# Attention phase rescheduled: layer norm for the next batch spread over two heads, per-step order on the scalar and vector engines rearranged, softmax normalisation split between two engines

A Trainium2 kernel in raw Bass, reviewed for correctness before it was run.

## The reference

~~~python
import numpy as np
import jax
import jax.numpy as jnp
def _softmax(x, axis=-1):
    return jax.nn.softmax(x, axis=axis)
def _gelu(x):
    return jax.nn.gelu(x, approximate=True)
def _silu(x):
    return jax.nn.silu(x)
def _sigmoid(x):
    return jax.nn.sigmoid(x)
def _layernorm(x, axis=-1, eps=1e-05):
    m = jnp.mean(x, axis=axis, keepdims=True)
    v = jnp.var(x, axis=axis, keepdims=True)
    return (x - m) / jnp.sqrt(v + eps)
def _scatter_add(tgt, idx, src, axis=0):
    return tgt.at[idx].add(src)
def _segment_sum(src, seg, n):
    return jax.ops.segment_sum(src, seg, n)
kernel_name = 'mk_adaln_d1_jaxref_r2_9c056e'
def setup_inputs(seed: int=0):
    np.random.seed(seed)
    _w = jnp.asarray
    def _L0_attn_setup():
        import jax, jax.numpy as jnp
        import numpy as np
        B, T, DM = (2, 1024, 512)
        DH = 128
        NH = DM // DH
        ROTARY_BASE = 10000.0
        def fractional_rope(x, base):
            dh = x.shape[-1]
            rot, skip = jnp.split(x, 2, axis=-1)
            width = rot.shape[-1]
            half = width // 2
            t = rot.shape[-2]
            positions = jnp.arange(t)[:, None]
            dims = jnp.arange(half)
            ang_freqs = jnp.power(base, -dims / half)[None, :]
            radians = positions * ang_freqs
            cos = jnp.cos(radians).astype(x.dtype)
            sin = jnp.sin(radians).astype(x.dtype)
            even, odd = jnp.split(rot, 2, axis=-1)
            r_even = even * cos - odd * sin
            r_odd = even * sin + odd * cos
            return jnp.concatenate([r_even, r_odd, skip], axis=-1)
        key = jax.random.key(seed)
        ks = jax.random.split(key, 5)
        scale = (1.0 / DM) ** 0.5
        x = jax.random.normal(ks[0], (B, T, DM), dtype=jnp.float32)
        wq = jax.random.normal(ks[1], (NH, DM, DH), dtype=jnp.float32) * scale
        wk = jax.random.normal(ks[2], (NH, DM, DH), dtype=jnp.float32) * scale
        wv = jax.random.normal(ks[3], (NH, DM, DH), dtype=jnp.float32) * scale
        wo = jax.random.normal(ks[4], (NH * DH, DM), dtype=jnp.float32) * (1.0 / (NH * DH)) ** 0.5
        return {'x': x, 'wq': wq, 'wk': wk, 'wv': wv, 'wo': wo}
    _L0_attn_in = _L0_attn_setup()
    def _L0_ffn_setup():
        import jax, jax.numpy as jnp
        import numpy as np
        HIDDEN = 512
        INTER = 2048
        key = jax.random.key(seed)
        k1, k2, k3, k4, k5 = jax.random.split(key, 5)
        hidden_states = jax.random.normal(k1, (4, 1024, HIDDEN), dtype=jnp.float32)
        W1 = jax.random.normal(k2, (HIDDEN, INTER), dtype=jnp.float32) * (1.0 / np.sqrt(HIDDEN))
        b1 = jax.random.normal(k3, (INTER,), dtype=jnp.float32) * 0.02
        W2 = jax.random.normal(k4, (INTER, HIDDEN), dtype=jnp.float32) * (1.0 / np.sqrt(INTER))
        b2 = jax.random.normal(k5, (HIDDEN,), dtype=jnp.float32) * 0.02
        return {'hidden_states': hidden_states, 'W1': W1, 'b1': b1, 'W2': W2, 'b2': b2}
    _L0_ffn_in = _L0_ffn_setup()
    _L0_c = _w((lambda *s: np.random.randn(*s).astype(np.float32) * 0.05)(8, 512))
    _L0_wmod = _w((lambda *s: np.random.randn(*s).astype(np.float32) * 0.05)(512, 6 * 512) * 512 ** (-0.5))
    _d = {'L0_attn_x': _L0_attn_in['x'], 'L0_attn_wq': _L0_attn_in['wq'], 'L0_attn_wk': _L0_attn_in['wk'], 'L0_attn_wv': _L0_attn_in['wv'], 'L0_attn_wo': _L0_attn_in['wo'], 'L0_ffn_W1': _L0_ffn_in['W1'], 'L0_ffn_b1': _L0_ffn_in['b1'], 'L0_ffn_W2': _L0_ffn_in['W2'], 'L0_ffn_b2': _L0_ffn_in['b2'], 'L0_c': _L0_c, 'L0_wmod': _L0_wmod}
    _x0 = _d['L0_attn_x']
    _d['L0_attn_x'] = jax.random.normal(jax.random.fold_in(jax.random.key(seed), 1), (8, 1024, 512), dtype=_x0.dtype)
    del _x0
    return _d
def reference(L0_attn_x, L0_attn_wq, L0_attn_wk, L0_attn_wv, L0_attn_wo, L0_ffn_W1, L0_ffn_b1, L0_ffn_W2, L0_ffn_b2, L0_c, L0_wmod):
    def _L0_attn_ref(x, wq, wk, wv, wo):
        import jax, jax.numpy as jnp
        import numpy as np
        B, T, DM = (2, 1024, 512)
        DH = 128
        NH = DM // DH
        ROTARY_BASE = 10000.0
        def fractional_rope(x, base):
            dh = x.shape[-1]
            rot, skip = jnp.split(x, 2, axis=-1)
            width = rot.shape[-1]
            half = width // 2
            t = rot.shape[-2]
            positions = jnp.arange(t)[:, None]
            dims = jnp.arange(half)
            ang_freqs = jnp.power(base, -dims / half)[None, :]
            radians = positions * ang_freqs
            cos = jnp.cos(radians).astype(x.dtype)
            sin = jnp.sin(radians).astype(x.dtype)
            even, odd = jnp.split(rot, 2, axis=-1)
            r_even = even * cos - odd * sin
            r_odd = even * sin + odd * cos
            return jnp.concatenate([r_even, r_odd, skip], axis=-1)
        b, t, dm = x.shape
        q = jnp.einsum('btd,hdk->bhtk', x, wq)
        k = jnp.einsum('btd,hdk->bhtk', x, wk)
        v = jnp.einsum('btd,hdk->bhtk', x, wv)
        q = fractional_rope(q, ROTARY_BASE)
        k = fractional_rope(k, ROTARY_BASE)
        inv_sqrt_dh = DH ** (-0.5)
        q = q * inv_sqrt_dh
        k = k * inv_sqrt_dh
        s = jnp.einsum('bhik,bhjk->bhij', q, k)
        i = jnp.arange(t)[:, None]
        j = jnp.arange(t)[None, :]
        mask = jnp.less(i, j).astype(s.dtype)
        s = s - 1e+30 * mask
        p = jax.nn.softmax(s, axis=-1)
        o = jnp.einsum('bhij,bhjv->bihv', p, v)
        o = jnp.reshape(o, (b, t, NH * DH))
        return jnp.einsum('bto,od->btd', o, wo)
    def _L0_ffn_ref(hidden_states, W1, b1, W2, b2):
        import jax, jax.numpy as jnp
        import numpy as np
        HIDDEN = 512
        INTER = 2048
        h = jax.nn.relu(jnp.einsum('bsh,hi->bsi', hidden_states, W1) + b1)
        return jnp.einsum('bsi,ih->bsh', h, W2) + b2
    x = L0_attn_x
    mod = (_silu(L0_c) @ L0_wmod).reshape(L0_c.shape[0], 6, 1, -1)
    sa, ca, ga, sb, cb, gb = (mod[:, 0], mod[:, 1], mod[:, 2], mod[:, 3], mod[:, 4], mod[:, 5])
    ga = (2 * (ga >= 0) - 1) * jnp.maximum(jnp.abs(ga), 0.25)
    gb = (2 * (gb >= 0) - 1) * jnp.maximum(jnp.abs(gb), 0.25)
    h = _layernorm(x, axis=-1) * (1 + ca) + sa
    x = x + ga * _L0_attn_ref(h, L0_attn_wq, L0_attn_wk, L0_attn_wv, L0_attn_wo)
    h = _layernorm(x, axis=-1) * (1 + cb) + sb
    x = x + gb * _L0_ffn_ref(h, L0_ffn_W1, L0_ffn_b1, L0_ffn_W2, L0_ffn_b2)
    return x
_drawn_inputs = setup_inputs
def setup_inputs(seed=0):
    import zlib
    import numpy as np
    out = dict(_drawn_inputs(seed))
    spreads = {}
    factors = {'L0_attn_wq': 8.0, 'L0_attn_wk': 8.0, 'L0_ffn_b1': 8.0, 'L0_ffn_b2': 8.0}
    for name, (base, spread) in spreads.items():
        noise = np.random.default_rng([zlib.crc32(name.encode()), seed]).standard_normal(out[name].shape)
        drawn = base * np.exp(spread * noise) if base else spread * noise
        out[name] = jnp.asarray(drawn.astype(out[name].dtype))
    for name, factor in factors.items():
        out[name] = (out[name] * factor).astype(out[name].dtype)
    return out
~~~

## The kernel before

This version passed the check below.

Parts that the change does not touch are left out, as marked.

~~~python
from contextlib import ExitStack
import numpy as np
import concourse.bass as bass
from concourse import mybir
F32 = mybir.dt.float32
F32R = mybir.dt.float32r
BF16 = mybir.dt.bfloat16
ALU = mybir.AluOpType
ACT = mybir.ActivationFunctionType
AX = mybir.AxisListType
P = 128
B, T, D = 8, 1024, 512
H, DH = 4, 128
INTER = 2048
KB = D // P
NT = T // P
IB = INTER // P
ROT = DH // 2
HALF = ROT // 2
QKV = 3 * DH
EPS = 1e-5
GATE_MIN = 0.25
MASKED = -1e30
STEPS = H * NT
CHUNKS = NT + NT // 2
GT = 4
GROUPS = NT // GT
SA, CA, GA, SB, CB, GB, B2G = range(7)
WO_STEP = [2, 3, 4, 6, 7, 8, 10, 11]
LN_STEP = STEPS - NT - 1
TAIL_STEPS = 14
def p_column(i):
    return P * (i * (i + 1) // 2)
def chunks_of(i):
    return [2 * i, 2 * i + 1] if i < NT // 2 else [NT // 2 + i]
class Step:
    def __init__(self, b, k, kind):
        self.b, self.k, self.kind = b, k, kind
        self.h, self.i = divmod(k, NT)
        self.n = b * STEPS + k
        self.scores = kind != "tail"
        self.project = self.has_project(k)
        self.turn = k == 0 and kind != "tail" or k > 0 and self.has_project(k - 1)
        self.out = [j for j, s in enumerate(WO_STEP) if s == k] if kind != "first" else []
    def has_project(self, k):
        return self.kind in ("first", "middle") or (self.kind == "last" and k < STEPS - NT)
    def has_chunk(self, s):
        if s < 0:
            return not (self.kind == "first" and self.h == 0)
        if s < NT:
            return not (self.kind == "first" and self.h == 0)
        return self.kind != "tail"
    def chunk_count(self, s):
        return self.b * (H * CHUNKS) + self.h * CHUNKS + s + 1 - NT
    def chunk(self, s):
        if s < 0:
            return 0, GT - 1, (self.h + 1) % 2
        if s < NT:
            return 1, s, (self.h + 1) % 2
        return 0, s - NT, self.h % 2
    def ln(self, step):
        t = self.k - LN_STEP - step
        return t if self.kind in ("first", "middle") and 0 <= t < NT else None
def batch_rows(engine, body):
    body(0, "first", STEPS)
    with engine.Fori(1, B - 1) as b:
        body(b, "middle", STEPS)
    body(B - 1, "last", STEPS)
    body(B, "tail", TAIL_STEPS)
def wait_alone(engine, semaphore, value, passed, at_least):
    value = value if isinstance(value, int) else engine.to_reg(value)
    engine.wait_ge(passed, at_least)
    engine.wait_ge(semaphore, value)
def prepare(nc, t, mod_table, w):
    with ExitStack() as ctx:
        def sb(name, shape, dt=F32):
            return ctx.enter_context(nc.sbuf_tensor(name, shape, dt))
        def sem(name):
            return ctx.enter_context(nc.semaphore(name))
# ... lines 80 to 91 left out
        acc = [ctx.enter_context(nc.psum_tensor(f"mod_acc{r}", [P, D], F32)) for r in range(6)]
# ... lines 93 to 121 left out
        def _(act):
            for j in range(4):
                if j >= 2:
                    act.wait_ge(split, 2 * (j - 1))
                for kb in range(KB):
                    if j < 3:
                        src = sources[j][:, kb * P:(kb + 1) * P, :].rearrange("h p k -> p h k")
                        act.dma_start(stage[:, j % 2, kb, :, :], src).then_inc(stage_in[j % 2], 16)
                    else:
                        act.dma_start(stage[:, 1, kb, :, :].rearrange("p h k -> p (h k)"),
                                      t["wo"][kb * P:(kb + 1) * P, :]).then_inc(stage_in[1], 16)
# ... lines 133 to 136 left out
        def _(dve):
# ... lines 138 to 142 left out
            def weights(j):
                dve.wait_ge(stage_in[j % 2], 16 * KB * (j // 2 + 1))
                for kb in range(KB):
                    src = stage[:, j % 2, kb, :, :]
                    if j < 3:
                        hi = w["wqkv_hi"][:, kb, :, j * DH:(j + 1) * DH]
                        lo = w["wqkv_lo"][:, kb, :, j * DH:(j + 1) * DH]
                    else:
                        hi = w["wo_hi"][:, kb, :].rearrange("p (h k) -> p h k", h=H)
                        lo = w["wo_lo"][:, kb, :].rearrange("p (h k) -> p h k", h=H)
                    f = 1.0 / DH if j == 0 else 1.0
                    if f == 1.0:
                        link(dve.tensor_copy(hi, src))
# ... lines 156 to 165 left out
            link(dve.reciprocal(r_cols[:], d_cols[:]))
            dve.tensor_tensor(silu[:], c_cols[:], r_cols[:], ALU.mult).then_inc(silu_done, 1)
            for j in range(4):
                weights(j)
# ... lines 170 to 172 left out
            for r in (CA, CB):
                dve.tensor_scalar(rows[:, r, :], acc[r][0:B, :], 1.0, None, ALU.add)
            for j, r in enumerate((GA, GB)):
                dve.tensor_scalar(mag[:, j, :], acc[r][0:B, :], -1.0, None, ALU.mult)
                link(dve.tensor_scalar(sign[:, j, :], acc[r][0:B, :], 0.0, 2.0, ALU.is_ge, ALU.mult))
                link(dve.tensor_tensor(mag[:, j, :], acc[r][0:B, :], mag[:, j, :], ALU.max))
                link(dve.tensor_scalar(mag[:, j, :], mag[:, j, :], GATE_MIN, None, ALU.max))
                link(dve.scalar_tensor_tensor(out=rows[:, r, :], in0=sign[:, j, :], scalar=-1.0,
                                              in1=mag[:, j, :], op0=ALU.add, op1=ALU.mult))
            dve.tensor_tensor(rows[:, B2G, :], rows[:, GB, :], b2_rows[:], ALU.mult).then_inc(rows_done, 1)
        @block.tensor
        def _(pe):
# ... lines 185 to 191 left out
def attention(nc, t, mod_table, x1, w):
    x_tiles = t["x"].rearrange("b (i p) d -> b i p d", p=P)
    x1_tiles = x1.rearrange("b (i p) d -> b i p d", p=P)
    with ExitStack() as ctx:
        def sb(name, shape, dt=F32):
            return ctx.enter_context(nc.sbuf_tensor(name, shape, dt))
        def psum(name, shape):
            return ctx.enter_context(nc.psum_tensor(name, shape, F32))
        def sem(name):
            return ctx.enter_context(nc.semaphore(name))
        def pair(name, shape):
            return sb(name + "_hi", shape, F32R), sb(name + "_lo", shape, F32R)
        wqkv_hi, wqkv_lo, wo_hi, wo_lo = w["wqkv_hi"], w["wqkv_lo"], w["wo_hi"], w["wo_lo"]
        ident = w["ident"]
# ... lines 206 to 210 left out
        oT_tile_hi, oT_tile_lo = pair("oT_tile", [P, H, P])
        probs = sb("probs", [P, p_column(NT)])
        oT = sb("oT", [P, H, T])
        x_ln = sb("x_ln", [P, 2, D])
# ... lines 215 to 227 left out
        row_sum = sb("row_sum", [P, NT])
        inv_sum = sb("inv_sum", [P, NT])
        s_ps = psum("scores_ps", [P, T])
        qkv_ps = psum("qkv_ps", [P, 512])
# ... lines 232 to 249 left out
        v_lo_done = sem("v_lo_done")
        max_done = sem("max_done")
        inv_done = sem("inv_done")
        qk_lo_done = sem("qk_lo_done")
        pT_lo_done = sem("pT_lo_done")
        hT_lo_done = sem("hT_lo_done")
        bn_done = sem("bn_done")
        mv_done = sem("mean_var_done")
        scaled = sem("x_scaled")
        normed = sem("x_normed")
        gated_done = sem("gated_done")
        half_set = sem("minus_half_set")
        rotated = sem("rotated")
        v_hi_done = sem("v_hi_done")
        probs_done = sem("probs_normalised")
        eps_done = sem("eps_added")
        rstd_done = sem("rstd_done")
        oT_hi_done = sem("oT_tile_hi_done")
        oT_lo_done = sem("oT_tile_lo_done")
        x1_done = sem("x1_done")
        x_ln_in = [sem(f"x_ln{j}_loaded") for j in range(2)]
        x_res_in = [sem(f"x_res{j}_loaded") for j in range(2)]
        x1_out = [sem(f"x1_{j}_stored") for j in range(2)]
        ln_rows_in = sem("ln_rows_loaded")
        ga_in = sem("ga_loaded")
        block = ctx.enter_context(nc.Block())
        @block.sync
        def _(sp):
            def load_ln(b, i):
                if not (isinstance(b, int) and b == 0 and i < 2):
                    sp.wait_ge(ln_turned, b * NT + i - 1)
# ... lines 281 to 298 left out
            for i in range(NT):
                load_ln(0, i)
            def body(b, kind, steps):
                for k in range(steps):
                    st = Step(b, k, kind)
                    if k == 1 and kind in ("first", "middle"):
                        load_ln_rows(b + 1)
                    for j in [j for j, s in enumerate(WO_STEP) if kind != "first" and s + 1 == k]:
                        store(b - 1, j)
                        if j + 2 < NT:
                            load_res(b - 1, j + 2)
                    if k == WO_STEP[-1] + 2 and kind != "tail":
                        load_ga(b)
                        load_res(b, 0)
                        load_res(b, 1)
                    t_ln = st.ln(-1)
                    if t_ln is not None:
                        load_ln(b + 1, t_ln)
            batch_rows(sp, body)
            for j in range(2):
                sp.wait_ge(x1_out[j], 16 * B * NT // 2)
        @block.tensor
        def _(pe):
            def three(out, a_hi, a_lo, b_hi, b_lo, start, stop):
                pe.matmul(out, a_hi, b_hi, start=start, stop=False)
                pe.matmul(out, a_hi, b_lo, start=False, stop=False)
                return pe.matmul(out, a_lo, b_hi, start=False, stop=stop)
            def project(b, h, i, kbs):
                if kbs[0] == 0:
                    pe.wait_ge(hT_lo_done, b * NT + i + 1)
                    if not (isinstance(b, int) and b == 0 and h == 0 and i == 0):
                        pe.wait_ge(nat_copied, b * STEPS + h * NT + i)
                cols = slice(i * P, (i + 1) * P)
                for kb in kbs:
                    ins = three(qkv_ps[:, 0:QKV], hT_hi[:, kb, cols], hT_lo[:, kb, cols],
                                wqkv_hi[:, kb, h, :], wqkv_lo[:, kb, h, :], kb == 0, kb == KB - 1)
                if kbs[-1] == KB - 1:
                    ins.then_inc(qkv_done, 1)
            def turn(n, i):
                pe.wait_ge(rotated, n + 1)
                if not (isinstance(n, int) and n == 0):
                    pe.wait_ge(qk_lo_done, n)
                pe.transpose(turn_ps[:, 0:P], nat[:, i % 2, 0:DH], ident[:])
                pe.transpose(turn_ps[:, P:2 * P], nat[:, i % 2, DH:2 * DH], ident[:]).then_inc(turned, 1)
            def scores(st):
                i, par = st.i, st.h % 2
                pe.wait_ge(qk_lo_done, st.n + 1)
                if not (st.kind == "first" and st.k == 0):
                    pe.wait_ge(exp_done, st.n)
                q_cols = slice(i * P, (i + 1) * P)
                for c in range(0, (i + 1) * P, 512):
                    end = min((i + 1) * P, c + 512)
                    diagonal = end == (i + 1) * P
                    ins = three(s_ps[:, c:end], qT_hi[:, q_cols], qT_lo[:, q_cols],
                                kT_hi[:, par, c:end], kT_lo[:, par, c:end], True, not diagonal)
                    if diagonal:
                        ins = pe.matmul(s_ps[:, i * P:end], w["ident16"][:], w["mask16"][:],
                                        start=False, stop=True)
                ins.then_inc(scores_done, 1)
            def slot(st, s):
                if s < CHUNKS and st.has_chunk(s):
                    group, j, _ = st.chunk(s)
                    last = GT * group + GT - 1
                    head = st.b * STEPS + (st.h - (1 if group == 1 else 0)) * NT
                    pe.wait_ge(probs_done, head + last + 1)
                    count = st.chunk_count(s)
                    if not (st.kind == "first" and st.h == 0 and s < NT + 2):
                        pe.wait_ge(pT_lo_done, count - 2)
                    for i in range(max(j, GT * group), GT * group + GT):
                        c = p_column(i) + j * P
                        o = (i - GT * group) * P
                        ins = pe.transpose(pT_ps[s % 2][:, o:o + P], probs[:, c:c + P], ident[:])
                    ins.then_inc(pT_done, 1)
                if st.has_chunk(s - 1):
                    group, j, par = st.chunk(s - 1)
                    pe.wait_ge(pT_lo_done, st.chunk_count(s - 1))
                    if j == 0 and not (st.kind == "first" and st.h == 0):
                        before = st.b * (2 * H) + 2 * st.h + (0 if group == 0 else -1)
                        pe.wait_ge(oT_done, before)
                    c0 = max(0, j - GT * group) * P
                    buf = (s - 1) % 2
                    three(o_ps[:, c0:], v_hi[:, par, j, :], v_lo[:, par, j, :],
                          pT_hi[:, buf, c0:], pT_lo[:, buf, c0:], j == 0,
                          j == GT * group + GT - 1).then_inc(pv_done, 1)
            def turn_ln(b, i):
                pe.wait_ge(normed, b * NT + i + 1)
# ... lines 385 to 391 left out
            def output(b, i):
                pe.wait_ge(oT_lo_done, b * NT + i + 1)
                if i == 0:
                    if not (isinstance(b, int) and b == B - 1):
                        pe.wait_ge(hT_lo_done, (b + 2) * NT)
                else:
                    pe.wait_ge(gated_done, b * NT + i)
                for h in range(H):
# ... lines 400 to 402 left out
            for i in range(NT):
# ... lines 404 to 406 left out
                if i > 1:
                    turn(i - 2, i - 2)
            project(0, 0, NT - 1, range(KB))
            turn(NT - 2, NT - 2)
            def body(b, kind, steps):
                for k in range(steps):
                    st = Step(b, k, kind)
                    i = st.i
                    nb, nh = (b + 1, 0) if st.h == H - 1 else (b, st.h + 1)
                    if kind == "tail" and k >= NT:
                        for j in st.out:
                            output(b - 1, j)
                        continue
                    if st.scores:
                        scores(st)
                    todo = chunks_of(i)
                    slot(st, todo[0])
                    if st.project:
                        project(nb, nh, i, range(0, KB // 2))
                    if len(todo) > 1:
                        slot(st, todo[1])
                    if st.project:
                        project(nb, nh, i, range(KB // 2, KB))
                    if st.turn:
                        turn(st.n + NT - 1, (i - 1) % NT)
                    for j in st.out:
                        output(b - 1, j)
                    t_ln = st.ln(0)
                    if t_ln is not None:
                        turn_ln(b + 1, t_ln)
            batch_rows(pe, body)
        @block.scalar
        def _(act):
            def natural(n, i):
                act.wait_ge(qkv_done, n + 1)
                if not (isinstance(n, int) and n < 2):
                    act.wait_ge(turned, n - 1)
                    act.wait_ge(v_lo_done, n - 1)
                act.activation(nat[:, i % 2, :], qkv_ps[:, 0:QKV], ACT.Copy).then_inc(nat_copied, 1)
            def v_high(n, i, par):
                act.wait_ge(nat_copied, n + 1)
                act.activation(v_hi[:, par, i, :], nat[:, i % 2, 2 * DH:QKV], ACT.Copy).then_inc(v_hi_done, 1)
            def oT_tile_hi_of(b, i):
                act.wait_ge(oT_done, b * (2 * H) + 2 * H - 1 + i // GT)
                if not (isinstance(b, int) and b == 0 and i == 0):
                    act.wait_ge(y_done, b * NT + i)
                act.activation(oT_tile_hi[:], oT[:, :, i * P:(i + 1) * P], ACT.Copy).then_inc(oT_hi_done, 1)
            def qk_hi(n, i, par):
                act.wait_ge(turned, n + 1)
                cols = slice(i * P, (i + 1) * P)
                act.activation(qT_hi[:, cols], turn_ps[:, 0:P], ACT.Copy)
                act.activation(kT_hi[:, par, cols], turn_ps[:, P:2 * P], ACT.Copy).then_inc(qk_hi_done, 1)
            def hT_hi_of(b, i):
                act.wait_ge(ln_turned, b * NT + i + 1)
                act.activation(hT_hi[:, :, i * P:(i + 1) * P], mix_ps[:].rearrange("p (k c) -> p k c", k=KB),
                               ACT.Copy).then_inc(hT_hi_done, 1)
            def pT_hi_of(st, s):
                if s < CHUNKS and st.has_chunk(s):
                    group, j, _ = st.chunk(s)
                    c0 = max(0, j - GT * group) * P
                    act.wait_ge(pT_done, st.chunk_count(s))
                    act.activation(pT_hi[:, s % 2, c0:], pT_ps[s % 2][:, c0:], ACT.Copy).then_inc(pT_hi_done, 1)
            def attended(st, s):
                if st.has_chunk(s - 1):
                    group, _, _ = st.chunk(s - 1)
                    act.wait_ge(pv_done, st.chunk_count(s - 1))
                    head = (st.h - 1) % H
                    if head == 0 and not (st.kind == "first"):
                        act.wait_ge(oT_lo_done, (st.b - 1) * NT + (group + 1) * GT)
                    act.activation(oT[:, head, group * GT * P:(group + 1) * GT * P], o_ps[:],
                                   ACT.Copy).then_inc(oT_done, 1)
            def exps(st):
                i = st.i
                W = (i + 1) * P
                act.wait_ge(max_done, st.n + 1)
                act.activation(probs[:, p_column(i):p_column(i) + W], s_ps[:, 0:W], ACT.Exp,
                               bias=neg_max[:, i:i + 1], accum_out=row_sum[:, i:i + 1]).then_inc(exp_done, 1)
            for i in range(NT):
                hT_hi_of(0, i)
                if i > 0:
                    natural(i - 1, i - 1)
                    v_high(i - 1, i - 1, 0)
                if i > 1:
                    qk_hi(i - 2, i - 2, 0)
            natural(NT - 1, NT - 1)
            v_high(NT - 1, NT - 1, 0)
            qk_hi(NT - 2, NT - 2, 0)
            def body(b, kind, steps):
                for k in range(steps):
                    st = Step(b, k, kind)
                    i = st.i
                    if st.turn and (k > 0 or kind != "first"):
                        n = st.n + NT - 1
                        natural(n, (i - 1) % NT)
                        v_high(n, (i - 1) % NT, (st.h + (i > 0)) % 2)
                    for j in st.out:
                        oT_tile_hi_of(b - 1, j)
                    if kind == "tail" and k > NT // 2:
                        continue
                    todo = chunks_of(i)
                    if i == 0:
                        attended(st, 0)
                    if i == NT // 2:
                        attended(st, NT)
                    if st.scores and len(todo) < 2:
                        exps(st)
                    pT_hi_of(st, todo[0])
                    if st.scores and len(todo) > 1:
                        exps(st)
                    if len(todo) > 1:
                        pT_hi_of(st, todo[1])
                    if st.turn:
                        qk_hi(st.n + NT - 1, (i - 1) % NT, (st.h + (i > 0)) % 2)
                    t_ln = st.ln(0)
                    if t_ln is not None:
                        hT_hi_of(b + 1, t_ln)
            batch_rows(act, body)
        @block.vector
        def _(dve):
            def ropes(n, i):
                dve.wait_ge(nat_copied, n + 1)
                if not (isinstance(n, int) and n == 0):
                    dve.wait_ge(rotated, n)
                qk = nat[:, i % 2, 0:2 * DH].rearrange("p (t c) -> p t c", t=2)
                even, odd = slice(0, HALF), slice(HALF, ROT)
                def table(name, part):
                    return w[name][:, i:i + 1, part].to_broadcast([P, 2, part.stop - part.start])
                dve.tensor_tensor(by_cos[:], qk[:, :, 0:ROT], table("cos", slice(0, ROT)), ALU.mult)
                dve.tensor_tensor(by_sin[:, :, even], qk[:, :, odd], table("sin", even), ALU.mult)
                dve.tensor_tensor(by_sin[:, :, odd], qk[:, :, even], table("sin", odd), ALU.mult).then_inc(ropes_done, 1)
            def rotate(n, i):
                dve.wait_ge(ropes_done, n + 1)
                qk = nat[:, i % 2, 0:2 * DH].rearrange("p (t c) -> p t c", t=2)
                dve.tensor_tensor(qk[:, :, 0:ROT], by_cos[:], by_sin[:], ALU.add).then_inc(rotated, 1)
            def v_low(n, i, par):
                dve.wait_ge(v_hi_done, n + 1)
                dve.tensor_tensor(v_lo[:, par, i, :], nat[:, i % 2, 2 * DH:QKV], v_hi[:, par, i, :].bitcast(F32),
                                  ALU.subtract).then_inc(v_lo_done, 1)
            def qk_lo(n, i, par):
                dve.wait_ge(qk_hi_done, n + 1)
                cols = slice(i * P, (i + 1) * P)
                dve.tensor_tensor(qT_lo[:, cols], turn_ps[:, 0:P], qT_hi[:, cols].bitcast(F32), ALU.subtract)
                dve.tensor_tensor(kT_lo[:, par, cols], turn_ps[:, P:2 * P], kT_hi[:, par, cols].bitcast(F32),
                                  ALU.subtract).then_inc(qk_lo_done, 1)
            def hT_lo_of(b, i):
                dve.wait_ge(hT_hi_done, b * NT + i + 1)
                dve.tensor_tensor(hT_lo[:, :, i * P:(i + 1) * P], mix_ps[:].rearrange("p (k c) -> p k c", k=KB),
                                  hT_hi[:, :, i * P:(i + 1) * P].bitcast(F32), ALU.subtract).then_inc(hT_lo_done, 1)
            def pT_lo_of(st, s):
                if s < CHUNKS and st.has_chunk(s):
                    group, j, _ = st.chunk(s)
                    c0 = max(0, j - GT * group) * P
                    dve.wait_ge(pT_hi_done, st.chunk_count(s))
                    dve.tensor_tensor(pT_lo[:, s % 2, c0:], pT_ps[s % 2][:, c0:], pT_hi[:, s % 2, c0:].bitcast(F32),
                                      ALU.subtract).then_inc(pT_lo_done, 1)
            def maxima(st):
                i = st.i
                dve.wait_ge(scores_done, st.n + 1)
                dve.tensor_reduce(neg_max[:, i:i + 1], s_ps[:, 0:(i + 1) * P], AX.X, ALU.max,
                                  negate=True).then_inc(max_done, 1)
            def inverse(st):
                dve.wait_ge(exp_done, st.n + 1)
                dve.reciprocal(inv_sum[:, st.i:st.i + 1], row_sum[:, st.i:st.i + 1]).then_inc(inv_done, 1)
            def ln_stats(b, i):
                dve.wait_ge(x_ln_in[i % 2], b * (NT // 2 * 16) + (i // 2 + 1) * 16)
                dve.bn_stats(stats[:, i % 2, :], x_ln[:, i % 2, :]).then_inc(bn_done, 1)
                wait_alone(dve, bn_done, b * NT + i + 1, bn_done, 1)
                dve.bn_aggr(mean_var[:, i % 2, :], stats[:, i % 2, :]).then_inc(mv_done, 1)
            def ln_apply(b, i):
                x = x_ln[:, i % 2, :]
                if i == 0:
                    dve.wait_ge(ln_rows_in, b * 32 + 32)
                dve.wait_ge(mv_done, b * NT + i + 1)
                dve.scalar_tensor_tensor(out=x, in0=x, scalar=mean_var[:, i % 2, 0:1], in1=row_ca[:],
                                         op0=ALU.subtract, op1=ALU.mult).then_inc(scaled, 1)
                dve.wait_ge(scaled, b * NT + i + 1)
                dve.wait_ge(rstd_done, b * NT + i + 1)
                dve.scalar_tensor_tensor(out=x, in0=x, scalar=rstd[:, i % 2, :], in1=row_sa[:],
                                         op0=ALU.mult, op1=ALU.add).then_inc(normed, 1)
            def oT_tile_lo_of(b, i):
                dve.wait_ge(oT_hi_done, b * NT + i + 1)
                dve.tensor_tensor(oT_tile_lo[:], oT[:, :, i * P:(i + 1) * P], oT_tile_hi[:].bitcast(F32),
                                  ALU.subtract).then_inc(oT_lo_done, 1)
            def gate(b, i):
# ... lines 591 to 593 left out
                if not (isinstance(b, int) and b == 0 and i == 0):
                    dve.wait_ge(x1_done, b * NT + i)
                dve.tensor_tensor(gated[:], mix_ps[:], row_ga[:], ALU.mult).then_inc(gated_done, 1)
            ln_stats(0, 0)
            for i in range(NT):
# ... lines 599 to 601 left out
                hT_lo_of(0, i)
                if i > 0:
                    ropes(i - 1, i - 1)
                    v_low(i - 1, i - 1, 0)
                    rotate(i - 1, i - 1)
                if i > 1:
                    qk_lo(i - 2, i - 2, 0)
            ropes(NT - 1, NT - 1)
            v_low(NT - 1, NT - 1, 0)
            rotate(NT - 1, NT - 1)
            qk_lo(NT - 2, NT - 2, 0)
            def body(b, kind, steps):
                for k in range(steps):
                    st = Step(b, k, kind)
                    i = st.i
                    if st.turn and (k > 0 or kind != "first"):
                        n = st.n + NT - 1
                        par = (st.h if i == 0 else st.h + 1) % 2
                        ropes(n, (i - 1) % NT)
                        v_low(n, (i - 1) % NT, par)
                        rotate(n, (i - 1) % NT)
                    for j in st.out:
                        oT_tile_lo_of(b - 1, j)
                    if kind != "first":
                        for j in [j for j, s in enumerate(WO_STEP) if s + 1 == k]:
                            gate(b - 1, j)
                    if kind == "tail" and k >= NT:
                        continue
                    todo = chunks_of(i)
                    if st.scores:
                        maxima(st)
                    pT_lo_of(st, todo[0])
                    if st.scores:
                        inverse(st)
                    t_ln = st.ln(0)
                    if t_ln is not None:
                        ln_apply(b + 1, t_ln)
                    if len(todo) > 1:
                        pT_lo_of(st, todo[1])
                    if st.turn:
                        qk_lo(st.n + NT - 1, (i - 1) % NT, (st.h + (i > 0)) % 2)
                    if t_ln is not None:
                        hT_lo_of(b + 1, t_ln)
                    t_ln = st.ln(-1)
                    if t_ln is not None:
                        ln_stats(b + 1, t_ln)
            batch_rows(dve, body)
        @block.gpsimd
        def _(pool):
            pool.memset(minus_half[:], -0.5).then_inc(half_set, 1)
            pool.wait_ge(half_set, 1)
            def normalise(st):
                i = st.i
                wait_alone(pool, inv_done, st.n + 1, half_set, 1)
                p = probs[:, p_column(i):p_column(i + 1)]
                pool.tensor_scalar(p, p, inv_sum[:, i:i + 1], None, ALU.mult).then_inc(probs_done, 1)
            def inverse_deviation(b, i):
                wait_alone(pool, mv_done, b * NT + i + 1, half_set, 1)
                pool.tensor_scalar(rstd[:, i % 2, :], mean_var[:, i % 2, 1:2], EPS, None, ALU.add).then_inc(eps_done, 1)
                pool.wait_ge(eps_done, b * NT + i + 1)
                pool.tensor_tensor(rstd[:, i % 2, :], rstd[:, i % 2, :], minus_half[:], ALU.pow).then_inc(rstd_done, 1)
            def residual(b, i):
                pool.wait_ge(gated_done, b * NT + i + 1)
                pool.wait_ge(x_res_in[i % 2], b * (NT // 2 * 16) + (i // 2 + 1) * 16)
                x = x_res[:, i % 2, :]
                pool.tensor_tensor(x, x, gated[:], ALU.add).then_inc(x1_done, 1)
            for i in range(NT):
                inverse_deviation(0, i)
            def body(b, kind, steps):
                for k in range(steps):
                    st = Step(b, k, kind)
                    i = st.i
                    if kind != "first":
                        for j in [j for j, s in enumerate(WO_STEP) if s + 1 == k]:
                            residual(b - 1, j)
                    if st.scores:
                        normalise(st)
                    t_ln = st.ln(-1)
                    if t_ln is not None:
                        inverse_deviation(b + 1, t_ln)
            batch_rows(pool, body)
def ffn(nc, t, mod_table, x1, out):
    x1_groups = x1.rearrange("b (g i p) d -> b g p i d", p=P, i=GT)
    out_groups = out.rearrange("b (g i p) d -> b g p i d", p=P, i=GT)
    N = GT * P
    LN_SLOT = [4, 7, 10, 13]
    with ExitStack() as ctx:
        def sb(name, shape, dt=F32):
            return ctx.enter_context(nc.sbuf_tensor(name, shape, dt))
        def psum(name):
            return ctx.enter_context(nc.psum_tensor(name, [P, 512], F32))
        def sem(name):
            return ctx.enter_context(nc.semaphore(name))
# ... lines 695 to 746 left out
        PIECES = 2 * KB
        def groups(engine, body):
            body(0, 0, "first")
            body(0, 1, "middle")
            with engine.Fori(1, B - 1) as b:
                body(b, 0, "middle")
                body(b, 1, "middle")
            body(B - 1, 0, "middle")
            body(B - 1, 1, "last")
        def after(b, g):
            return (b, 1) if g == 0 else (b + 1, 0)
        def tiles(b, g):
            return b * (GROUPS * GT) + g * GT
        @block.sync
        def _(sp):
# ... lines 762 to 765 left out
            def load_ln_rows(b):
                if not (isinstance(b, int) and b == 0):
                    sp.wait_ge(normed, b * (GROUPS * GT))
                    sp.wait_ge(biased, b * (GROUPS * GT))
                for r, row in ((CB, row_cb), (SB, row_sb), (B2G, row_b2g)):
                    sp.dma_start(row[:], mod_table[b, r, :].partition_broadcast(P)).then_inc(ln_rows_in, 16)
            def load_gb(b):
                if not (isinstance(b, int) and b == 0):
                    sp.wait_ge(z_out, b * (GROUPS * GT))
                sp.dma_start(row_gb[:], mod_table[b, GB, :].partition_broadcast(P)).then_inc(gb_in, 16)
            def store(b, g):
# ... lines 777 to 812 left out
        def _(pe):
            def three(out_ps, a_hi, a_lo, b_hi, b_lo, start, stop):
                pe.matmul(out_ps, a_hi, b_hi, start=start, stop=False)
                pe.matmul(out_ps, a_hi, b_lo, start=False, stop=False)
                return pe.matmul(out_ps, a_lo, b_hi, start=False, stop=stop)
            def turn(b, g, j):
                n = tiles(b, g) + j
                pe.wait_ge(normed, n + 1)
# ... lines 821 to 888 left out
        def _(dve):
# ... lines 890 to 908 left out
            def ln_apply(b, g, j):
# ... lines 910 to 915 left out
                dve.scalar_tensor_tensor(out=xn[:, j % 2, :], in0=x[:, g, j, :], scalar=mean_var[:, j % 2, 0:1],
                                         in1=row_cb[:], op0=ALU.subtract, op1=ALU.mult).then_inc(scaled, 1)
                dve.wait_ge(scaled, n + 1)
                dve.wait_ge(rstd_done, n + 1)
                dve.scalar_tensor_tensor(out=xn[:, j % 2, :], in0=xn[:, j % 2, :], scalar=rstd[:, j % 2, :],
                                         in1=row_sb[:], op0=ALU.mult, op1=ALU.add).then_inc(normed, 1)
            def hT_lo_of(b, g, j):
                cols = slice(j * P, (j + 1) * P)
# ... lines 924 to 931 left out
            def gate(b, g, j):
# ... lines 933 to 936 left out
                if not (isinstance(n, int) and n < 2):
                    dve.wait_ge(summed, n - 1)
                dve.tensor_tensor(gated[:, j % 2, :], z_ps[j][:], row_gb[:], ALU.mult).then_inc(z_out, 1)
            for j in range(PIECES):
                split_weights(j)
# ... lines 942 to 965 left out
        def _(pool):
            pool.memset(minus_half[:], -0.5).then_inc(half_set, 1)
            pool.wait_ge(half_set, 1)
            def inverse_deviation(b, g, j):
                n = tiles(b, g) + j
                wait_alone(pool, mv_done, n + 1, half_set, 1)
                pool.tensor_scalar(rstd[:, j % 2, :], mean_var[:, j % 2, 1:2], EPS, None, ALU.add).then_inc(eps_done, 1)
                pool.wait_ge(eps_done, n + 1)
                pool.tensor_tensor(rstd[:, j % 2, :], rstd[:, j % 2, :], minus_half[:], ALU.pow).then_inc(rstd_done, 1)
# ... lines 975 to 997 left out
def build(nc, t, out):
    mod_table = nc.dram_tensor("mod_table", [B, 7, D], F32, kind="Internal").ap()
    x1 = nc.dram_tensor("x1", [B, T, D], F32, kind="Internal").ap()
    with ExitStack() as ctx:
        def sb(name, shape, dt=F32):
            return ctx.enter_context(nc.sbuf_tensor(name, shape, dt))
# ... lines 1004 to 1022 left out
_NAMES = {"L0_attn_x": "x", "L0_attn_wq": "wq", "L0_attn_wk": "wk", "L0_attn_wv": "wv", "L0_attn_wo": "wo",
          "L0_ffn_W1": "W1", "L0_ffn_b1": "b1", "L0_ffn_W2": "W2", "L0_ffn_b2": "b2", "L0_c": "c", "L0_wmod": "wmod"}
def kernel(**inputs):
# ... lines 1026 to 1030 left out
    for short, a in {**named, **tables()}.items():
        arrays[f"in_{short}"] = a
        t[short] = nc.dram_tensor(f"in_{short}", a.shape, mybir.dt.from_np(a.dtype), kind="ExternalInput").ap()
    out = nc.dram_tensor("out", (B, T, D), F32, kind="ExternalOutput").ap()
# ... lines 1035 to 1038 left out
~~~

## The change

The change shortens the critical path of each attention step. Layer norm of the next batch starts at step 16 and takes one tile every second step, with its loads issued three steps ahead. The vector engine takes the row maximum first, and the scalar engine places the exponentials between the two probability-transpose copies. The last row tile of each group of four is normalised on the vector engine, counted by a new semaphore `last_probs_done`, so that the transposes waiting for it start sooner.

~~~diff
--- before.py
+++ after.py
@@ -26,9 +26,10 @@
 GT = 4
 GROUPS = NT // GT
 SA, CA, GA, SB, CB, GB, B2G = range(7)
 WO_STEP = [2, 3, 4, 6, 7, 8, 10, 11]
-LN_STEP = STEPS - NT - 1
+LN_STEP = (H - 2) * NT
+LN_EVERY = 2
 TAIL_STEPS = 14
 def p_column(i):
     return P * (i * (i + 1) // 2)
 def chunks_of(i):
@@ -58,10 +59,10 @@
         if s < NT:
             return 1, s, (self.h + 1) % 2
         return 0, s - NT, self.h % 2
     def ln(self, step):
-        t = self.k - LN_STEP - step
-        return t if self.kind in ("first", "middle") and 0 <= t < NT else None
+        t, rest = divmod(self.k - LN_STEP - step, LN_EVERY)
+        return t if self.kind in ("first", "middle") and rest == 0 and 0 <= t < NT else None
 def batch_rows(engine, body):
     body(0, "first", STEPS)
     with engine.Fori(1, B - 1) as b:
         body(b, "middle", STEPS)
@@ -261,8 +262,9 @@
         half_set = sem("minus_half_set")
         rotated = sem("rotated")
         v_hi_done = sem("v_hi_done")
         probs_done = sem("probs_normalised")
+        last_probs_done = sem("last_probs_normalised")
         eps_done = sem("eps_added")
         rstd_done = sem("rstd_done")
         oT_hi_done = sem("oT_tile_hi_done")
         oT_lo_done = sem("oT_tile_lo_done")
@@ -310,9 +312,9 @@
                     if k == WO_STEP[-1] + 2 and kind != "tail":
                         load_ga(b)
                         load_res(b, 0)
                         load_res(b, 1)
-                    t_ln = st.ln(-1)
+                    t_ln = st.ln(-3)
                     if t_ln is not None:
                         load_ln(b + 1, t_ln)
             batch_rows(sp, body)
             for j in range(2):
@@ -357,11 +359,11 @@
                 ins.then_inc(scores_done, 1)
             def slot(st, s):
                 if s < CHUNKS and st.has_chunk(s):
                     group, j, _ = st.chunk(s)
-                    last = GT * group + GT - 1
-                    head = st.b * STEPS + (st.h - (1 if group == 1 else 0)) * NT
-                    pe.wait_ge(probs_done, head + last + 1)
+                    done = (st.b * H + st.h - (1 if group == 1 else 0)) * GROUPS + group + 1
+                    pe.wait_ge(probs_done, done * (GT - 1))
+                    pe.wait_ge(last_probs_done, done)
                     count = st.chunk_count(s)
                     if not (st.kind == "first" and st.h == 0 and s < NT + 2):
                         pe.wait_ge(pT_lo_done, count - 2)
                     for i in range(max(j, GT * group), GT * group + GT):
@@ -494,28 +496,28 @@
             def body(b, kind, steps):
                 for k in range(steps):
                     st = Step(b, k, kind)
                     i = st.i
+                    todo = chunks_of(i)
                     if st.turn and (k > 0 or kind != "first"):
-                        n = st.n + NT - 1
-                        natural(n, (i - 1) % NT)
-                        v_high(n, (i - 1) % NT, (st.h + (i > 0)) % 2)
+                        natural(st.n + NT - 1, (i - 1) % NT)
+                    if kind == "tail" and k > NT // 2:
+                        for j in st.out:
+                            oT_tile_hi_of(b - 1, j)
+                        continue
+                    if i == 0:
+                        attended(st, 0)
+                    if len(todo) > 1:
+                        pT_hi_of(st, todo[0])
+                    if st.turn and (k > 0 or kind != "first"):
+                        v_high(st.n + NT - 1, (i - 1) % NT, (st.h + (i > 0)) % 2)
                     for j in st.out:
                         oT_tile_hi_of(b - 1, j)
-                    if kind == "tail" and k > NT // 2:
-                        continue
-                    todo = chunks_of(i)
-                    if i == 0:
-                        attended(st, 0)
+                    if st.scores:
+                        exps(st)
                     if i == NT // 2:
                         attended(st, NT)
-                    if st.scores and len(todo) < 2:
-                        exps(st)
-                    pT_hi_of(st, todo[0])
-                    if st.scores and len(todo) > 1:
-                        exps(st)
-                    if len(todo) > 1:
-                        pT_hi_of(st, todo[1])
+                    pT_hi_of(st, todo[-1])
                     if st.turn:
                         qk_hi(st.n + NT - 1, (i - 1) % NT, (st.h + (i > 0)) % 2)
                     t_ln = st.ln(0)
                     if t_ln is not None:
@@ -566,8 +568,13 @@
                                   negate=True).then_inc(max_done, 1)
             def inverse(st):
                 dve.wait_ge(exp_done, st.n + 1)
                 dve.reciprocal(inv_sum[:, st.i:st.i + 1], row_sum[:, st.i:st.i + 1]).then_inc(inv_done, 1)
+            def normalise(st):
+                i = st.i
+                dve.wait_ge(inv_done, st.n + 1)
+                p = probs[:, p_column(i):p_column(i + 1)]
+                dve.tensor_scalar(p, p, inv_sum[:, i:i + 1], None, ALU.mult).then_inc(last_probs_done, 1)
             def ln_stats(b, i):
                 dve.wait_ge(x_ln_in[i % 2], b * (NT // 2 * 16) + (i // 2 + 1) * 16)
                 dve.bn_stats(stats[:, i % 2, :], x_ln[:, i % 2, :]).then_inc(bn_done, 1)
                 wait_alone(dve, bn_done, b * NT + i + 1, bn_done, 1)
@@ -613,32 +620,33 @@
             def body(b, kind, steps):
                 for k in range(steps):
                     st = Step(b, k, kind)
                     i = st.i
+                    todo = chunks_of(i)
+                    if st.scores:
+                        maxima(st)
+                    if len(todo) > 1:
+                        pT_lo_of(st, todo[0])
                     if st.turn and (k > 0 or kind != "first"):
                         n = st.n + NT - 1
-                        par = (st.h if i == 0 else st.h + 1) % 2
                         ropes(n, (i - 1) % NT)
-                        v_low(n, (i - 1) % NT, par)
+                        v_low(n, (i - 1) % NT, (st.h + (i > 0)) % 2)
                         rotate(n, (i - 1) % NT)
                     for j in st.out:
                         oT_tile_lo_of(b - 1, j)
+                    if st.scores:
+                        inverse(st)
+                        if i % GT == GT - 1:
+                            normalise(st)
                     if kind != "first":
                         for j in [j for j, s in enumerate(WO_STEP) if s + 1 == k]:
                             gate(b - 1, j)
-                    if kind == "tail" and k >= NT:
-                        continue
-                    todo = chunks_of(i)
-                    if st.scores:
-                        maxima(st)
-                    pT_lo_of(st, todo[0])
-                    if st.scores:
-                        inverse(st)
                     t_ln = st.ln(0)
                     if t_ln is not None:
                         ln_apply(b + 1, t_ln)
-                    if len(todo) > 1:
-                        pT_lo_of(st, todo[1])
+                    if kind == "tail" and k >= NT:
+                        continue
+                    pT_lo_of(st, todo[-1])
                     if st.turn:
                         qk_lo(st.n + NT - 1, (i - 1) % NT, (st.h + (i > 0)) % 2)
                     if t_ln is not None:
                         hT_lo_of(b + 1, t_ln)
@@ -673,9 +681,9 @@
                     i = st.i
                     if kind != "first":
                         for j in [j for j, s in enumerate(WO_STEP) if s + 1 == k]:
                             residual(b - 1, j)
-                    if st.scores:
+                    if st.scores and i % GT < GT - 1:
                         normalise(st)
                     t_ln = st.ln(-1)
                     if t_ln is not None:
                         inverse_deviation(b + 1, t_ln)
~~~

## The check

The check is the build for the chip, then a run in the instruction-level simulator with its race detector on. The run must end, and the outputs must be finite and agree with the reference within bounds. The ways it can end:

A. it passes
B. a data race: two accesses to the same memory (SBUF, PSUM or DRAM) that nothing orders, a PSUM bank conflict among them
C. a semaphore race: a wait that different increments can meet, or an increment or clear that is not ordered with a wait and can change what the wait sees
D. deadlock or hang: instructions wait on each other for ever, whether the build finds the cycle, the simulator stops, or the run times out
E. NaN or inf turns up in an output or on the way
F. wrong values: finite, but they differ from the reference by more than the check allows
G. a read of memory that was never written or still holds another tile's data, or an access out of bounds
H. the build refuses the kernel: no space, an operand or instruction that the hardware rules do not allow, or a check of the builder such as low-precision accumulation
I. the chip stops the program with an error

## The review, before the run

**Probability normalisation.** Pool now increments `probs_done` three times per group, and the vector engine increments `last_probs_done` once. The PE computes `done = (b*H + h - (group==1))*GROUPS + group + 1` and waits for `done * (GT - 1)` and `done`. The first group gives 3 and 1. The last group, in the tail with b=8, gives 192 and 64, which equals 8·4·2 groups. Each semaphore has one writer. The two engines write different row tiles of `probs`. The vector engine's `normalise` waits for `inv_done`, and its `inverse` already waited for `exp_done`. Safe.

**`hT` overwritten earlier.** Tile t of batch b+1 is written at step 16+2t, and `project(b, 3, t)` reads the old tile at step 16+t. Only t=0 shares a step. There `turn_ln` follows both projection halves in PE order, and the scalar engine waits for `ln_turned`. The Trainium skill's TensorE page says matmuls complete in program order, and the reuse of `pT_hi` already relies on that. `project(b+1, 0, i)` at step 24+i needs tile i from step 16+2i, which is at most step 30 for i=7. Safe.

**Layer norm buffers.** `load_ln` for tile t runs at step 13+2t and waits for tile t-2, which was turned at step 12+2t. Stats run at 15+2t and apply at 16+2t. `mean_var` and `rstd` keep two slots, and `ln_apply` waits for `rstd_done` before either is reused. `mix_ps` is free, because the last `gate` is at step 12. Safe.

**PSUM.** `s_ps` passes through `scores_done`, `max_done` and `exp_done`. `pT_ps` passes through `pT_done`, `pT_hi_done` and `pT_lo_done`. `o_ps` is guarded by `pv_done` and `oT_done`. At i=4, `attended(st, NT)` after `exps` needs the PV in slot 8, which does not depend on that step's `exps`. No bank is left unordered.

**Scalar engine order.** `v_high` moves later and still follows `natural`. `attended` at k=8 needs output tiles 0 to 3, done by k=6. At k=12 it needs tile 7, done at k=11. For tail steps with k > 4 the scalar engine stores its output tiles and reaches `continue` before any `pT_hi_of`. Safe.

**Vector engine in the tail: the least trusted place.** The old body reached `if kind == "tail" and k >= NT: continue` before any `pT_lo_of`. In the new body `if len(todo) > 1: pT_lo_of(st, todo[0])` stands near the top, and the `continue` comes only after `ln_apply`.

`TAIL_STEPS` is 14, so k reaches 8 with h=1 and i=0, and `chunks_of(0)` is [0, 1]. In `pT_lo_of` the only guard is `st.has_chunk(0)`. It returns `not (self.kind == "first" and self.h == 0)`, which is true for the tail.

The vector engine therefore waits for `pT_hi_done` to reach `chunk_count(0)` = 8·48 + 1·12 + 0 + 1 − 8 = 389. The increments available are:

- first batch: 4 + 3·12 = 40
- seven further batches: 7·48 = 336
- tail, h=0: 8

The total is 384. The scalar engine issues no `pT_hi_of` past tail step 4, and the PE runs no `slot` for tail k ≥ 8, so the wait can never be met.

The vector engine stops before `oT_tile_lo_of(7, 5)` and `gate(7, 4)`. The PE then waits in `output` for `oT_lo_done`, Pool waits for `gated_done`, and sync waits for `x1_out`. Nothing recovers.

**Doubt before that point.** Pool's `tensor_scalar` goes through `wait_alone`, while the vector engine's `normalise` uses a plain register-valued wait. A build rule could object to that. `scalar_tensor_tensor` and `reciprocal` already take such waits on this engine, so this is unlikely.

**Numerics.** Same arithmetic, same dtypes.

A 3%, B 3%, C 1%, D 87%, E 0.5%, F 1%, G 0.5%, H 3.5%, I 0.5%

Forecast: D.

## The result

The version deadlocked.

~~~text
DeadlockException: Deadlock detected!
simulate(): machine quiescent with 8 timeline(s) still parked — deadlock:
  core 0 I-10031: parked on SemWait { wait: SyncWait { sync_type: semaphore, id: 139, ant_name: Some("gated_done"), wait_mode: sem_ge_imm, wait_value: Some(61), wait_reg: None }, receive_overhead_ns: 8 }
  core 0 I-5207: parked on SemWait { wait: SyncWait { sync_type: semaphore, id: 148, ant_name: Some("oT_tile_lo_done"), wait_mode: sem_ge_imm, wait_value: Some(62), wait_reg: None }, receive_overhead_ns: 12 }
  core 0 I-532: parked on SemWait { wait: SyncWait { sync_type: semaphore, id: 149, ant_name: Some("x1_done"), wait_mode: sem_ge_imm, wait_value: Some(61), wait_reg: None }, receive_overhead_ns: 0 }
  core 0 I-6983: parked on SemWait { wait: SyncWait { sync_type: semaphore, id: 121, ant_name: Some("y_done"), wait_mode: sem_ge_imm, wait_value: Some(62), wait_reg: None }, receive_overhead_ns: 8 }
  core 0 I-6985: parked on DeviceAcquire { device: Engine { engine: Activation, component: WAIT_STAGE }, role: OTHER, parts: DeviceParts { mask: 65535, mode: 0 } }
  core 0 I-9498: parked on SemWait { wait: SyncWait { sync_type: semaphore, id: 125, ant_name: Some("pT_hi_done"), wait_mode: sem_ge_imm, wait_value: Some(389), wait_reg: None }, receive_overhead_ns: 7 }
  core 0 I-9500: parked on DeviceAcquire { device: Engine { engine: DVE, component: WAIT_STAGE }, role: OTHER, parts: DeviceParts { mask: 65535, mode: 0 } }
  core 0 I-9502: parked on DeviceAcquire { device: Engine { engine: DVE, component: WAIT_STAGE }, role: OTHER, parts: DeviceParts { mask: 65535, mode: 0 } }
  The program has branches, so an instruction said to be still to come may never run.
  Core 0: DVE is stuck at I-9498 (TensorTensor, kernel.py:562): pT_hi_done (Sem125) is 384 and must be >= 389. Everything found on this core that adds to it has run; ACT I-6966 (Activation, kernel.py:470) is the last in program order.
  Core 0: PE is stuck at I-5207 (EventSemaphore, just before kernel.py:325): oT_tile_lo_done (Sem148) is 61 and must be >= 62. DVE I-9500 (TensorTensor, kernel.py:595) would add 1, but comes 1 instruction after I-9498, where DVE is stuck; 2 more instructions would add to it.
  Core 0: SP is stuck at I-532 (DMACopy, kernel.py:299): x1_done (Sem149) is 60 and must be >= 61. PL I-10032 (TensorTensor, kernel.py:675) would add 1, but comes 1 instruction after I-10031, where PL is stuck; 3 more instructions would add to it.
[cut]
~~~

## The repair

A later version passed the same check. Against the failing version:

~~~diff
--- before.py
+++ after.py
@@ -40,22 +40,20 @@
         self.h, self.i = divmod(k, NT)
         self.n = b * STEPS + k
         self.scores = kind != "tail"
         self.project = self.has_project(k)
         self.turn = k == 0 and kind != "tail" or k > 0 and self.has_project(k - 1)
         self.out = [j for j, s in enumerate(WO_STEP) if s == k] if kind != "first" else []
     def has_project(self, k):
         return self.kind in ("first", "middle") or (self.kind == "last" and k < STEPS - NT)
     def has_chunk(self, s):
-        if s < 0:
-            return not (self.kind == "first" and self.h == 0)
         if s < NT:
-            return not (self.kind == "first" and self.h == 0)
+            return not (self.kind == "first" and self.h == 0 or self.kind == "tail" and self.h > 0)
         return self.kind != "tail"
     def chunk_count(self, s):
         return self.b * (H * CHUNKS) + self.h * CHUNKS + s + 1 - NT
     def chunk(self, s):
         if s < 0:
             return 0, GT - 1, (self.h + 1) % 2
         if s < NT:
             return 1, s, (self.h + 1) % 2
         return 0, s - NT, self.h % 2
~~~

## Why

**The fault.** In the vector engine's `body`, the change moved the first `pT_lo_of` up and the tail's exit down. The old order was `if kind == "tail" and k >= NT: continue`, then `todo = chunks_of(i)`, then the `pT_lo_of` calls. The new order has `if len(todo) > 1: pT_lo_of(st, todo[0])` near the top of each step, and the `continue` only after `ln_apply`.

The old `continue` was the vector engine's only protection against chunks in tail steps 8 to 11; in steps 12 and 13 the chunk numbers are 8 and 9, for which `has_chunk` is already false in the tail. The guard inside `pT_lo_of` does not give it. `has_chunk(s)` for `s < NT` returned `not (self.kind == "first" and self.h == 0)`, which is true for the tail at every head.

**The arithmetic.** `TAIL_STEPS` is 14, so the tail reaches k = 8, where h = 1, i = 0 and `chunks_of(0)` is [0, 1]. `pT_lo_of(st, 0)` waits for `pT_hi_done` to reach `chunk_count(0)` = 8·48 + 12 + 0 + 1 − 8 = 389.

The scalar engine supplies 40 increments in the first batch, 336 in the seven batches after it and 8 in tail steps 0 to 3. That is 384. From k = 5 on its tail reaches `continue` before any `pT_hi_of`, and the PE runs no `slot` at k ≥ 8.

The tool prints the same numbers: "pT_hi_done (Sem125) is 384 and must be >= 389. Everything found on this core that adds to it has run". With b = 8, 389 fits only h = 1, s = 0.

**The other parked engines.** This is not a cycle at its root. It is a wait with no increment left, and the rest queue behind it.
- At step 8 of the vector engine's body, `oT_tile_lo_of(7, 5)` and `gate(7, 4)` come after the stuck call.
- The PE's `output(7, 5)` waits for `oT_lo_done` at 62, and it is 61.
- Pool's `residual(7, 4)` waits for `gated_done` at 61.
- Sync waits for `x1_done` at 61, which that residual would add.
- The scalar engine has passed tile 5 and waits in `oT_tile_hi_of(7, 6)` for `y_done` at 62. The increments of `y_done` are in lines left out. That they come from `output` is an inference.

**The repair.** The line that cures it is `return not (self.kind == "first" and self.h == 0 or self.kind == "tail" and self.h > 0)`. It makes `has_chunk` false for tail steps with h > 0. The surplus calls at k = 8, 9, 10 and 11, which would have waited for 389, 391, 393 and 395, then do nothing. Those chunks have no transposes behind them, so no needed work is dropped. It is a cure, not a silencing.

The deleted `if s < 0` branch has no part in it. A negative `s` now falls into the `s < NT` branch, and the answer differs only for a tail step with h > 0. No call asks about a negative `s` there, because the PE and the scalar engine both leave the step earlier. This deletion was not run apart from the other line.

The rest of the change is untouched by the repair and passed with it: the layer norm spacing, the split normalisation and the new order of calls. Skipping the first `pT_lo_of` when `kind == "tail" and k >= NT` should also work (not run). Nothing shown says whether the new schedule is faster.

## On a chip

A chip would hang too, because the vector engine would wait for a semaphore value that no instruction in the program can produce. The count rests on the code and the tool message. The Trainium skill's page "Debugging Trainium Hangs" lists unsatisfiable semaphore waits among the causes of kernel hangs, and says that a run which outlives the limit ends with `NRT_TIMEOUT` or with status 1204; no chip run is shown.

## The review in hindsight

The forecast and the cause were both right. The deciding step was to compare where the old and new vector bodies leave a tail step, and then to ask whether `has_chunk` could replace the lost exit: "the only guard is `st.has_chunk(0)`". Working out both sides, 389 wanted against 384 supplied, closed the question, and the tool printed the same two numbers. The review also named the two calls that would be cut off, `oT_tile_lo_of(7, 5)` and `gate(7, 4)`, and the PE and Pool waits behind them.

One detail differs. The review has sync waiting for `x1_out`, while the tool shows it earlier, at `x1_done` 61. The call `store(b - 1, j)` precedes the final `x1_out` loop, but the wait itself is in lines left out. The scalar engine's wait on `y_done` was not predicted. Neither affects the outcome.

## What to carry to other kernels

When calls are moved across a `continue` in an unrolled schedule, list for the first, last and tail trips which calls now run that did not run before. Check that the guard inside each moved call is true only when the producing engine also issues its half. For each counted semaphore, add up every increment in the whole program and compare the sum with the largest value any wait asks for. A shared predicate such as `has_chunk` that is right only because its callers exit early can fail once a call is moved ahead of that exit.
